# A change to a kernel

A Trainium2 kernel in raw Bass. Each change is traced through the code before it is run; then its result is given, and at the end why.

## The inputs

From the reference program:

~~~python
kernel_name = 'mk_decoder_preln_d4_seqx_r8_9e159d'
~~~

The reference program's inputs, by name, type and shape:

~~~text
x: float32 [8, 256, 128]
ctx_1024: float32 [8, 64, 128]
mask_1xSxS2_if1: int32 [1, 256, 64]
L0_attn_Wq: float32 [128, 128]
L0_attn_Wk: float32 [128, 128]
L0_attn_Wv: float32 [128, 128]
L0_attn_Wo: float32 [128, 128]
L0_attn_norm_w: float32 [16]
L0_xattn_Wq: float32 [128, 128]
L0_xattn_bq: float32 [128]
L0_xattn_Wk: float32 [128, 128]
L0_xattn_bk: float32 [128]
L0_xattn_Wv: float32 [128, 128]
L0_xattn_bv: float32 [128]
L0_xattn_Wo: float32 [128, 128]
L0_xattn_bo: float32 [128]
L0_ffn_weight: float32 [128, 128]
L0_ffn_bias: float32 [128]
L1_attn_W_kv: float32 [128, 32]
L1_attn_g_kv: float32 [32]
L1_attn_W_kdec: float32 [32, 128]
L1_attn_W_vdec: float32 [32, 128]
L1_attn_W_q: float32 [128, 64]
L1_attn_W_qdec: float32 [64, 128]
L1_attn_W_krope: float32 [128, 512]
L1_attn_W_qrope: float32 [64, 512]
L1_attn_W_o: float32 [128, 128]
L1_ffn_centroids: float32 [16, 128]
L1_ffn_expert_biases: float32 [16]
L1_ffn_Wr: float32 [16, 128, 128]
L1_ffn_br: float32 [16, 128]
L1_ffn_Ws: float32 [2, 128, 128]
L1_ffn_bs: float32 [2, 128]
L2_attn_q_proj_weight: float32 [128, 128]
L2_attn_k_proj_weight: float32 [128, 128]
L2_attn_v_proj_weight: float32 [128, 128]
L2_attn_o_proj_weight: float32 [128, 128]
L2_xattn_Wq: float32 [128, 128]
L2_xattn_bq: float32 [128]
L2_xattn_Wk: float32 [128, 128]
L2_xattn_bk: float32 [128]
L2_xattn_Wv: float32 [128, 128]
L2_xattn_bv: float32 [128]
L2_xattn_Wo: float32 [128, 128]
L2_xattn_bo: float32 [128]
L2_ffn_router_w: float32 [64, 128]
L2_ffn_e_bias: float32 [64]
L2_ffn_gate_w: float32 [64, 128, 64]
L2_ffn_up_w: float32 [64, 128, 64]
L2_ffn_down_w: float32 [64, 64, 128]
L2_ffn_sh_gate_w: float32 [128, 256]
L2_ffn_sh_up_w: float32 [128, 256]
L2_ffn_sh_down_w: float32 [256, 128]
L3_attn_wq: float32 [128, 128]
L3_attn_wk: float32 [128, 128]
L3_attn_wv: float32 [128, 128]
L3_attn_wo: float32 [128, 128]
L3_attn_norm1_w: float32 [128]
L3_attn_norm2_w: float32 [128]
L3_attn_w1: float32 [512, 128]
L3_attn_w2: float32 [128, 512]
L3_attn_w3: float32 [512, 128]
L3_xattn_Wq: float32 [128, 128]
L3_xattn_bq: float32 [128]
L3_xattn_Aq: float32 [16, 128]
L3_xattn_Bq: float32 [128, 16]
L3_xattn_Wf: float32 [256, 128]
L3_xattn_bf: float32 [256]
L3_xattn_Af: float32 [16, 128]
L3_xattn_Bf: float32 [256, 16]
L3_xattn_Wp: float32 [128, 128]
L3_xattn_bp: float32 [128]
L3_xattn_Ap: float32 [16, 128]
L3_xattn_Bp: float32 [128, 16]
L3_ffn_Wr: float32 [8, 128]
L3_ffn_W1: float32 [8, 512, 128]
L3_ffn_b1: float32 [8, 512]
L3_ffn_W2: float32 [8, 128, 512]
L3_ffn_b2: float32 [8, 128]
~~~

## The kernel

This version passes the check below. Parts that the changes do not touch are left out, as marked.

~~~python
from contextlib import ExitStack, contextmanager
import numpy as np
# ... lines 3 to 8 stand in the diff
ACT = mybir.ActivationFunctionType
X = mybir.AxisListType.X
ds = bass.ds
P = 128
B = 8
S = 256
T = S // P
TILES = B * T
C = 64
NEG = -1.0e30
LN_EPS = 1e-5
class Steps:
    def __init__(self, eng, sem, turn, per_turn):
        self.eng, self.sem, self.turn, self.per_turn, self.n = eng, sem, turn, per_turn, 0
    def done(self, instruction):
        instruction.then_inc(self.sem, 1)
        self.n += 1
    def settle(self):
        self.eng.wait_ge(self.sem, self.turn * self.per_turn + self.n)
    def close(self):
        assert self.n == self.per_turn, (self.n, self.per_turn)
@contextmanager
def layer(nc, name):
    with ExitStack() as own:
        sems = []
        def sem(what):
            sems.append(own.enter_context(nc.semaphore(f"{name}_{what}")))
            return sems[-1]
        def sb(what, shape, dtype=F32):
            return own.enter_context(nc.sbuf_tensor(f"{name}_{what}", shape, dtype))
# ... lines 39 to 50 left out
    for _ in range(3):
# ... lines 52 to 59 left out
    own = Steps(dve, sem, 0, NORM_STEPS)
# ... lines 61 to 88 left out
def linear_attention(nc, net):
    H, D, G = 8, 16, 2
    J = H // G
    w = net.weights["L0_attn"]
    ident, tril_kq = net.ident, net.tril_kq
    ps = net.psum
    with layer(nc, "l0a") as (sem, sb):
        h = sb("h", [P, T, P])
        h_ready, norm_step = sem("h_ready"), sem("norm_step")
        hT = sb("hT", [P, S])
# ... lines 99 to 128 left out
            def _(pool):
                pool.memset(qT[:], 0.0).then_inc(cleared, 1)
                pool.memset(v1[:], 0.0).then_inc(cleared, 1)
                pool.wait_ge(cleared, 2)
                pool.memset(v1[:, :, :, D:D + 1], 1.0).then_inc(cleared, 1)
# ... lines 134 to 245 left out
    def turn(b, behind=True, ahead=True):
        for lead, step in steps:
# ... lines 248 to 250 left out
    for lead, step in steps:
        if lead > 0:
            step(0)
    turn(0, behind=False)
# ... lines 255 to 257 left out
    for lead, step in steps:
        if lead < 0:
            step(B - 1)
def is_first(b):
    return isinstance(b, int) and b == 0
# ... lines 263 to 276 left out
        self.net, self.w = net, net.weights[name]
# ... lines 278 to 280 left out
        self.hT = sb("hT", [P, S])
# ... lines 282 to 292 left out
        self.step, self.tok_ready = sem("prep_step"), sem("tok_ready")
        self.per_turn = 4 + (T + 3 if self.rope else 0)
# ... lines 295 to 322 left out
        own = Steps(dve, self.step, b, self.per_turn)
# ... lines 324 to 362 left out
def self_attention(nc, net, name, Projections, finish, finish_steps, before=None):
    w = net.weights[name]
    ident, ident_bf = net.ident, net.ident_bf
    ps = net.psum
# ... lines 367 to 384 left out
        tok_psum, operands = sem("tok_psum"), sem("operands")
# ... lines 386 to 399 left out
        def chunk(i):
            per = wide
            n, part = i // per, i % per
            pairs = PAIRS // per
            return n, part * pairs, pairs
# ... lines 405 to 505 left out
                def rows_turn(b):
                    pe.wait_ge(oT_ready, b + 1)
                    for t in range(T):
                        for g in range(4):
                            last = pe.transpose(oTT_ps[:, t, g * P:(g + 1) * P], oT[:, g, t * P:(t + 1) * P], ident)
                    last.then_inc(oTT_psum, 1)
# ... lines 512 to 579 left out
                def rows_turn(b):
                    dve.wait_ge(oTT_psum, b + 1)
                    ov = oTT_ps.rearrange("p t (h e) -> p (t h) e", e=32)
                    dve.reciprocal(rden[:], ov[:, :, D8:D8 + 1]).then_inc(inverted, 1)
                    dve.wait_ge(inverted, b + 1)
                    dve.tensor_tensor(o[:], ov[:, :, 0:D8], rden[:].to_broadcast([P, T * H16, D8]), ALU.mult).then_inc(on_ready, 1)
# ... lines 586 to 604 left out
def cross_attention(nc, net, name):
# ... lines 606 to 608 left out
    R = 16
    ident, ident_bf = net.ident, net.ident_bf
    ps = net.psum
    with layer(nc, name) as (sem, sb):
        norm_step, cleared = sem("norm_step"), sem("cleared")
        h, hT = sb("h", [P, T, P]), sb("hT", [P, S])
        low = sb("low", [R, B * C])
# ... lines 616 to 645 left out
        with nc.Block() as block:
# ... lines 647 to 670 left out
            def _(pe):
# ... lines 672 to 738 left out
                def rows_turn(b):
                    pe.wait_ge(oT_ready, b + 1)
                    for t in range(T):
                        for a in range(2):
                            last = pe.transpose(oTT_ps[:, (2 * t + a) * P:(2 * t + a + 1) * P], oT[:, a, t * P:(t + 1) * P], ident)
                    last.then_inc(oTT_psum, 1)
# ... lines 745 to 803 left out
            def _(dve):
# ... lines 805 to 812 left out
                def score_turn(b):
                    for t in range(T):
                        dve.wait_ge(s1_psum, T * b + t + 1)
                        dve.tensor_reduce(nmax[:, t, :], slot(t).rearrange("p a (h c) -> p (a h) c", c=C), X, ALU.max,
                                          negate=True).then_inc(s1_read, 1)
                    dve.wait_ge(s1_read, T * (b + 1))
                    split_maxima(dve, b, nmax, nrest, mparts, m_step, m_ready)
                def rows_turn(b):
                    dve.wait_ge(oTT_psum, b + 1)
                    ov = oTT_ps.rearrange("p (g e) -> p g e", e=32)
                    dve.reciprocal(rden[:], ov[:, :, 2 * D8:2 * D8 + 2]).then_inc(inverted, 1)
                    dve.wait_ge(inverted, b + 1)
                    dve.tensor_tensor(o[:], ov[:, :, 0:2 * D8].rearrange("p g (j d) -> p g j d", j=2),
                                      rden[:].unsqueeze(3).to_broadcast([P, T * PAIRS, 2, D8]), ALU.mult).then_inc(on_ready, 1)
# ... lines 827 to 834 left out
def l3_cross(nc, net):
# ... lines 836 to 849 stand in the diff
        self.found = sb("found", [P, T, 8])
        self.left = sb("left", [P, T, E + 8])
        self.taken = sb("taken", [P, T, E])
        self.weights = sb("weights", [P, T, E])
        if groups:
            self.best = sb("best", [P, T, groups, 8])
            self.gseen, self.gleft = sb("gseen", [P, T, groups + 8]), sb("gleft", [P, T, groups + 8])
# ... lines 857 to 869 stand in the diff
    def constants(self, pool):
        pool.memset(self.seen[:], -BIG).then_inc(self.set_up, 1)
        pool.memset(self.found[:], -BIG).then_inc(self.set_up, 1)
        if self.groups:
            pool.memset(self.gseen[:], -BIG).then_inc(self.set_up, 1)
# ... lines 875 to 897 stand in the diff
            own.settle()
            own.done(dve.tensor_tensor(self.gseen[:, :, 0:self.groups], self.best[:, :, :, 0], self.best[:, :, :, 1], ALU.add))
# ... lines 900 to 905 left out
            own.done(dve.tensor_tensor(grouped, grouped, self.open[:].unsqueeze(3).to_broadcast([P, T, self.groups, width]), ALU.mult))
            own.settle()
# ... lines 908 to 930 stand in the diff
            own.settle()
            own.done(dve.tensor_scalar(self.total[:], self.total[:], self.normed, None, ALU.add))
# ... lines 933 to 935 left out
            dve.tensor_tensor(self.weights[:], self.weights[:], self.total[:].unsqueeze(2).to_broadcast([P, T, E]),
                              ALU.mult).then_inc(self.routed, 1)
        else:
            dve.sem_inc(self.routed, 1)
        self.steps = own.n
# ... lines 941 to 952 stand in the diff
    ident = net.ident
    per_group = {"gated": 2, "gelu": 1, "linear": 1}[kind]
    N_GROUPS = E // per_group
    unit = {"gated": 3 * P, "gelu": 2 * P, "linear": P}[kind]
    y_ps = ps[:, 0:CHUNKS, :].rearrange("p a c -> p (a c)")
# ... lines 958 to 964 stand in the diff
            router = Router(name, w, E, take, groups, normed, sem, sb)
# ... lines 966 to 971 stand in the diff
            if E:
                @block.sync
                def _(sp):
                    sp.wait_ge(wT_ready, B)
                    sp.dma_start(net.scratch[0:E, :], wT[:]).then_inc(w_stored, 16)
                    sp.wait_ge(w_stored, 16)
            @block.gpsimd
# ... lines 979 to 991 stand in the diff
                        last = pe.transpose(hT_ps[:, t * P:(t + 1) * P], h[:, t, :], ident)
# ... lines 993 to 1015 stand in the diff
                if rows:
                    rows.scales(dve, norm_step)
                else:
# ... lines 1019 to 1055 stand in the diff
                def _(sp):
                    def load(group, k):
                        sp.dma_start(wt[k][:].unsqueeze(1), net.expert_dram[name][:, ds(group, 1), :]).then_inc(wt_loaded[k], 16)
                        for j in range(per_group):
                            part = P // per_group
                            sp.dma_start(spread[k][j * part:(j + 1) * part, :],
                                         net.scratch[ds(group * per_group + j, 1), :].partition_broadcast(part)
# ... lines 1063 to 1089 stand in the diff
                if kind == "linear":
# ... lines 1091 to 1216 stand in the diff
        tail_steps = RESIDUAL_STEPS + (1 if rows else 0)
        with nc.Block() as block:
            @block.tensor
            def _(pe):
                with pe.Fori(0, B) as b:
                    pe.wait_ge(yT_ready, b + 1)
                    pe.wait_ge(tail_step, tail_steps * b)
                    for t in range(T):
                        last = pe.transpose(rows_ps[:, t * P:(t + 1) * P], yT[:, t * P:(t + 1) * P], ident)
                    last.then_inc(y_psum, 1)
            @block.scalar
            def _(act):
                with act.Fori(0, B) as b:
                    act.wait_ge(y_psum, b)
                    if kind == "linear":
                        act.activation(yT[:], y_ps[:, ds(b * S, S)], ACT.Identity, bias=shared_bias[:]).then_inc(yT_ready, 1)
                    else:
                        act.copy(yT[:], y_ps[:, ds(b * S, S)]).then_inc(yT_ready, 1)
# ... lines 1235 to 1251 left out
def whole_cross(nc, net, name):
# ... lines 1253 to 1255 left out
    ident = net.ident
    ps = net.psum
    with layer(nc, name) as (sem, sb):
        norm_step = sem("norm_step")
        h, hT = sb("h", [P, T, P]), sb("hT", [P, S])
# ... lines 1261 to 1266 left out
        nmax, total = sb("nmax", [P, T]), sb("total", [P, T])
# ... lines 1268 to 1277 left out
        pT_ps, o_ps, y_ps = ps[0:C, 3, 0:S], ps[:, 4, 0:S], ps[:, 5, 0:T * P]
        last_use = o_psum if projected else y_psum
        with nc.Block() as block:
            @block.gpsimd
            def _(pool):
                if projected:
                    pool.wait_ge(v_ready, B)
                with pool.Fori(0, B) as b:
                    pool.wait_ge(last_use, b)
                    pool.tensor_copy(vb[:].unsqueeze(1), v[:, ds(b, 1), :]).then_inc(vb_ready, 1)
            @block.tensor
            def _(pe):
# ... lines 1290 to 1303 left out
                def query_turn(b):
                    if projected:
                        pe.wait_ge(hT_ready, b + 1)
                        pe.matmul(q_ps, w["Wq"], hT[:], start=True, stop=True).then_inc(q_psum, 1)
                def score_turn(b):
                    pe.wait_ge(q_ready if projected else hT_ready, b + 1)
                    for t in range(T):
                        last = pe.matmul(s_ps[:, t * C:(t + 1) * C], qT[:, t * P:(t + 1) * P], kT[:, ds(b * C, C)], start=True, stop=True)
                    last.then_inc(s_psum, 1)
# ... lines 1313 to 1319 stand in the diff
                    pe.wait_ge(vb_ready, b + 1)
                    pe.wait_ge(tail_step, tail_steps * b)
# ... lines 1322 to 1361 left out
            def _(dve):
# ... lines 1363 to 1375 left out
                def score_turn(b):
                    own = Steps(dve, s_step, b, 2)
                    dve.wait_ge(s_psum, b + 1)
                    scores = s_ps.rearrange("p (t c) -> p t c", t=T)
# ... lines 1380 to 1419 left out
def quantised_linear(nc, net):
    w = net.weights["L0_ffn"]
    ps = net.psum
    FP8_MAX = 448.0
    RMAX = bass.bass_isa.ReduceOp.max
    with layer(nc, "L0_ffn") as (sem, sb):
# ... lines 1426 to 1435 left out
        norm_step, h_ready, max_step, scale_step, amax_ready, all_ready = (
# ... lines 1437 to 1442 left out
            def _(pool):
                pool.wait_ge(amax_ready, 2)
                pool.partition_all_reduce(amax_all[:], amax[:], P, RMAX).then_inc(all_ready, 1)
# ... lines 1446 to 1457 left out
            def _(act):
                with act.Fori(0, B) as b:
                    act.wait_ge(hqT_psum, b + 1)
                    act.copy(hqT[:], hqT_ps).then_inc(hqT_ready, 1)
# ... lines 1462 to 1500 left out
class LowRankProjections:
    dtype = F32
    expands = 1
    Q_RANK, KV_RANK, ROPE = 64, 32, 32
# ... lines 1505 to 1508 left out
    def __init__(self, net, name, sem, sb, ps):
        self.net, self.w, self.ps = net, net.weights[name], ps
        R = self.Q_RANK + self.KV_RANK
        self.R = R
        self.h, self.hT, self.cT = sb("h", [P, T, P]), sb("hT", [P, S]), sb("cT", [P, S])
# ... lines 1514 to 1523 left out
        self.v_psum, self.v_ready, self.step = sem("v_psum"), sem("v_ready"), sem("prep_step")
# ... lines 1525 to 1578 left out
        own = Steps(dve, self.step, b, 4 + ROOT_STEPS)
# ... lines 1580 to 1623 left out
        net = self.net
        own = Steps(dve, sem, 0, 4 + ROOT_STEPS)
# ... lines 1626 to 1656 left out
        self.net, self.w = net, net.weights["L3_attn_ffn"]
    def scales(self, dve, sem):
        net = self.net
        own = Steps(dve, sem, 0, 8 + ROOT_STEPS)
# ... lines 1661 to 1693 left out
def prologue(nc, net, held):
    def keep(name, shape, dtype):
        return held.enter_context(nc.sbuf_tensor(name, shape, dtype))
    net.ident_bf = keep("ident_bf", [P, P], BF16)[:]
    net.late_keys, net.early_queries = keep("late_keys", [P, 4 * P], BF16), keep("early_queries", [P, 4 * P], BF16)
    net.late_context, net.early_rows = keep("late_context", [P, 8 * C], BF16), keep("early_rows", [P, 2 * C], BF16)
    net.of_head, net.of_pair = keep("of_head", [P, 16, P], BF16), keep("of_pair", [P, 8, P], BF16)
    net.ctx = keep("ctx", [P, B * C // P, P], F32)
    net.ctx_rows = keep("ctx_rows", [C, B, P], F32)
    net.ctxT = keep("ctxT", [P, B * C], F32)
    net.ctxT2 = keep("ctxT2", [P, B, 2 * C], F32)
    net.low2 = keep("low2", [16, B, 2 * C], F32)
    consts = net.weights["consts"]
    net.head_rows = consts["head_rows"]
# ... lines 1708 to 1711 left out
            def _(sp):
                sp.dma_start(net.ctx[:], net.ctx_dram.rearrange("(n p) d -> p n d", p=P)).then_inc(ctx_loaded, 16)
                sp.dma_start(net.ctx_rows[:], net.ctx_dram.rearrange("(b c) d -> c b d", c=C)).then_inc(ctx_loaded, 16)
# ... lines 1715 to 1717 left out
                pool.tensor_copy(net.ident_bf, consts["ident"]).then_inc(made, 1)
# ... lines 1719 to 1727 left out
            def _(pe):
                pe.wait_ge(net.loaded["consts"], 16)
                pe.wait_ge(ctx_loaded, 32)
                for n in range(B * C // P):
                    last = pe.transpose(net.psum[:, 0, n * P:(n + 1) * P], net.ctx[:, n, :], net.ident)
                last.then_inc(ctx_psum, 1)
            @block.scalar
            def _(act):
                act.wait_ge(ctx_psum, 1)
                act.copy(net.ctxT[:], net.psum[:, 0, :]).then_inc(ctx_ready, 1)
                act.wait_ge(ctx_ready, 1)
                for j in range(2):
                    act.copy(net.ctxT2[:, :, j * C:(j + 1) * C], net.ctxT[:].rearrange("p (b c) -> p b c", c=C)).then_inc(ctx_ready, 1)
            @block.vector
            def _(dve):
                dve.wait_ge(net.loaded["x"], 32)
                with dve.Fori(0, TILES) as n:
                    dve.bn_stats(net.stats[:, ds(n, 1), :], net.x[:, ds(n, 1), :]).then_inc(moments, 1)
def program(nc, inputs, fields, out, names=tuple(LAYERS)):
    with ExitStack() as held:
        class net:
            pass
        net.psum = held.enter_context(nc.psum_tensor("psum", [P, 8, 512], F32))
        net.x = held.enter_context(nc.sbuf_tensor("x", [P, TILES, P], F32))
        net.loaded = {}
        net.stats = held.enter_context(nc.sbuf_tensor("stats", [P, TILES, 6], F32))
        net.mean, net.var, net.rstd, net.norm_a, net.norm_b, net.norm_c, net.root2 = (
            held.enter_context(nc.sbuf_tensor(name, [P, TILES], F32))
            for name in ("mean", "var", "rstd", "norm_a", "norm_b", "norm_c", "root2"))
        net.y = held.enter_context(nc.sbuf_tensor("y", [P, TILES, P], F32))
        net.mask = held.enter_context(nc.sbuf_tensor("mask", [P, T, C], I32))
        net.loaded["mask"] = held.enter_context(nc.semaphore("loaded_mask"))
        nc.sync.dma_start(net.mask[:], inputs["mask"].rearrange("(t p) c -> p t c", p=P)).then_inc(net.loaded["mask"], 16)
        net.weights = {}
        packs = [n for n in fields if n == "consts" or {"L3_attn_ffn": "L3_attn"}.get(n, n) in names]
        tiles = {}
# ... lines 1764 to 1770 left out
        net.ident = net.weights["consts"]["ident"]
        net.tril_kq = net.weights["consts"]["tril_kq"]
        net.ctx_dram = inputs["ctx"]
        net.expert_dram = {n: inputs[f"{n}_experts"] for n in names if f"{n}_experts" in inputs}
        net.scratch = nc.dram_tensor("scratch", (64, B * S), F32, kind="Internal").ap()
# ... lines 1776 to 1786 left out
    spread = np.zeros((w.shape[0], heads, slot), w.dtype)
# ... lines 1788 to 1882 left out
        E, D, H = a["L2_ffn_gate_w"].shape
        up = [a[f"L2_ffn_{n}_w"].reshape(E // 2, 2, D, H).transpose(2, 0, 1, 3).reshape(D, E // 2, 2 * H) for n in ("gate", "up")]
        down = a["L2_ffn_down_w"].reshape(E // 2, 2 * H, D).transpose(1, 0, 2)
        return np.concatenate(up + [down], axis=2)
    if name == "L3_ffn":
        E, M, D = a["L3_ffn_W1"].shape
        up = a["L3_ffn_W1"].reshape(E, M // P, P, D).transpose(3, 0, 1, 2)
        down = a["L3_ffn_W2"].reshape(E, D, M // P, P).transpose(3, 0, 2, 1)
# ... lines 1891 to 1897 left out
    arrays, fields = {"x": a["x"].reshape(B * S, P), "ctx": a["ctx_1024"].reshape(B * C, P),
                      "mask": a["mask_1xSxS2_if1"].reshape(S, C)}, {}
# ... lines 1900 to 1902 left out
        at, fields[pack], columns = 0, {}, []
# ... lines 1904 to 1915 left out
    inputs = {n: nc.dram_tensor(f"in_{n}", v.shape, mybir.dt.from_np(v.dtype), kind="ExternalInput").ap() for n, v in arrays.items()}
# ... lines 1917 to 1923 left out
~~~

## The check

Each version is built for the chip and then run in the instruction-level simulator with its race detector on. The run must end, and the outputs must be finite and agree with the reference within bounds. A version can fail by a data race, a semaphore race, a deadlock, NaN or inf, wrong values, a read of memory that it has not written, or a refusal by the build. The simulator fills memory that was never written with NaN and refuses most reads of bytes that still belong to an earlier tile.

## Change 1, to the kernel above

~~~diff
--- before.py
+++ after.py
@@ -3,6 +3,7 @@
 import concourse.bass as bass
 from concourse import mybir
 F32 = mybir.dt.float32
+F32R = mybir.dt.float32r
 BF16 = mybir.dt.bfloat16
 I32 = mybir.dt.int32
 ALU = mybir.AluOpType
@@ -836,14 +837,18 @@
     cross_attention(nc, net, "L3_xattn")
 CHUNK = 512
 CHUNKS = B * S // CHUNK
+LAG = 2
+SPLIT_AT = 2
 BIG = 3.0e38
 class Router:
     def __init__(self, name, w, E, take, groups, normed, sem, sb):
         self.w, self.E, self.take, self.groups, self.normed = w, E, take, groups, normed
         self.bias = w["rbias"] if "rbias" in w else None
-        self.shift = sb("shift", [P, T])
-        self.raw = sb("raw", [P, T, E])
-        self.scores = sb("scores", [P, T, E])
+        self.mark = sb("mark", [P, 1])
+        self.shift = sb("shift", [P, TILES])
+        self.raw = sb("raw", [P, TILES, E])
+        self.scores = sb("scores", [P, TILES, E])
+        self.totals = sb("totals", [P, TILES])
         self.total = sb("total", [P, T])
         self.seen = sb("seen", [P, T, E + 8])
         self.top = sb("top", [P, T, 8])
@@ -857,13 +862,14 @@
             self.open = sb("open", [P, T, groups])
             self.shut = sb("shut", [P, T, groups])
         self.step, self.set_up = sem("router_step"), sem("router_set_up")
-        self.logits_psum, self.shifted, self.scored, self.routed = (
-            sem("logits_psum"), sem("shifted"), sem("scored"), sem("routed"))
+        self.logits_psum, self.raw_ready, self.shifted, self.scored, self.routed = (
+            sem("logits_psum"), sem("raw_ready"), sem("shifted"), sem("scored"), sem("routed"))
+        self.logits_read = self.scored if groups else self.raw_ready
         per = 2 * T + (take < 8) + 2
         if groups:
             per += 1 + T * groups + 1 + (2 * T + 1) + 4
         else:
-            per += 3
+            per += 2
         if normed is not None:
             per += 3
         self.per_turn = per
@@ -875,23 +881,39 @@
         self.n_constants = 3 if self.groups else 2
     def take_first(self, own, seen, left, n, width):
         dve = own.eng
+        dve.tensor_copy(self.mark[:], self.found[:, 0, 0:1])
         for t in range(T):
             own.done(dve.max(self.top[:, t, :], seen[:, t, 0:width]))
         own.settle()
         if n < 8:
             own.done(dve.tensor_copy(self.found[:, :, 0:n], self.top[:, :, 0:n]))
             own.settle()
+        dve.tensor_copy(self.mark[:], self.seen[:, 0, 0:1])
         for t in range(T):
             own.done(dve.match_replace(left[:, t, :], (self.found if n < 8 else self.top)[:, t, :], seen[:, t, :], BIG))
         own.settle()
-    def vector(self, dve, b, logits):
+    def shifts(self, dve, b, logits):
+        if self.groups:
+            return
+        dve.wait_ge(self.logits_psum, b + 1)
+        raw = self.raw[:, ds(b * T, T), :]
+        if self.bias is not None:
+            dve.tensor_tensor(raw, logits, self.bias.unsqueeze(1).to_broadcast([P, T, self.E]), ALU.add).then_inc(self.raw_ready, 1)
+        else:
+            dve.tensor_copy(raw, logits).then_inc(self.raw_ready, 1)
+        dve.wait_ge(self.raw_ready, b + 1)
+        dve.tensor_reduce(self.shift[:, ds(b * T, T)], raw, X, ALU.max, negate=True).then_inc(self.shifted, 1)
+    def vector(self, dve, b):
         own = Steps(dve, self.step, b, self.per_turn)
         E, seen = self.E, self.seen[:, :, 0:self.E]
+        scores = self.scores[:, ds(b * T, T), :]
+        dve.wait_ge(self.routed, b)
         if self.groups:
             dve.wait_ge(self.scored, b + 1)
-            own.done(dve.tensor_tensor(seen, self.scores[:], self.bias.unsqueeze(1).to_broadcast([P, T, E]), ALU.add))
+            own.done(dve.tensor_tensor(seen, scores, self.bias.unsqueeze(1).to_broadcast([P, T, E]), ALU.add))
             own.settle()
             width = E // self.groups
+            dve.tensor_copy(self.mark[:], self.seen[:, 0, 0:1])
             for t in range(T):
                 for g in range(self.groups):
                     own.done(dve.max(self.best[:, t, g, :], self.seen[:, t, g * width:(g + 1) * width]))
@@ -908,23 +930,16 @@
             own.done(dve.tensor_tensor(grouped, grouped, self.shut[:].unsqueeze(3).to_broadcast([P, T, self.groups, width]), ALU.add))
             own.settle()
         else:
-            dve.wait_ge(self.logits_psum, b + 1)
-            if self.bias is not None:
-                own.done(dve.tensor_tensor(self.raw[:], logits, self.bias.unsqueeze(1).to_broadcast([P, T, E]), ALU.add))
-                own.settle()
-            else:
-                own.done(dve.tensor_copy(self.raw[:], logits))
-                own.settle()
-            dve.tensor_reduce(self.shift[:], self.raw[:], X, ALU.max, negate=True).then_inc(self.shifted, 1)
             dve.wait_ge(self.scored, T * (b + 1))
-            own.done(dve.reciprocal(self.total[:], self.total[:]))
+            own.done(dve.reciprocal(self.total[:], self.totals[:, ds(b * T, T)]))
             own.settle()
-            own.done(dve.tensor_tensor(seen, self.scores[:], self.total[:].unsqueeze(2).to_broadcast([P, T, E]), ALU.mult))
+            own.done(dve.tensor_tensor(seen, scores, self.total[:].unsqueeze(2).to_broadcast([P, T, E]), ALU.mult))
             own.settle()
         self.take_first(own, self.seen[:], self.left[:], self.take, E)
         own.done(dve.tensor_scalar(self.taken[:], self.left[:, :, 0:E], BIG / 2, None, ALU.is_ge))
         own.settle()
-        own.done(dve.tensor_tensor(self.weights[:], self.taken[:], self.scores[:] if self.groups else seen, ALU.mult))
+        dve.wait_ge(self.wT_psum, b)
+        own.done(dve.tensor_tensor(self.weights[:], self.taken[:], scores if self.groups else seen, ALU.mult))
         own.settle()
         if self.normed is not None:
             own.done(dve.tensor_reduce(self.total[:], self.weights[:], X, ALU.add))
@@ -941,12 +956,13 @@
     def scalar(self, act, b, logits):
         if self.groups:
             act.wait_ge(self.logits_psum, b + 1)
-            act.activation(self.scores[:], logits, ACT.Sigmoid).then_inc(self.scored, 1)
+            act.activation(self.scores[:, ds(b * T, T), :], logits, ACT.Sigmoid).then_inc(self.scored, 1)
         else:
             act.wait_ge(self.shifted, b + 1)
             for t in range(T):
-                act.activation(self.scores[:, t, :], self.raw[:, t, :], ACT.Exp, bias=self.shift[:, t:t + 1],
-                               accum_out=self.total[:, t:t + 1]).then_inc(self.scored, 1)
+                n = ds(b * T + t, 1)
+                act.activation(self.scores[:, n, :], self.raw[:, n, :], ACT.Exp, bias=self.shift[:, n],
+                               accum_out=self.totals[:, n]).then_inc(self.scored, 1)
 def mixture(nc, net, name, E=0, take=0, groups=0, normed=None, M=1, kind="gated", shared=0, rows=None):
     w = net.weights[name]
     ps = net.psum
@@ -958,7 +974,14 @@
     def chunk(c):
         return slice(c * CHUNK, (c + 1) * CHUNK)
     with layer(nc, name) as (sem, sb):
-        hT_all = sb("hT_all", [P, B * S])
+        split = kind != "linear"
+        if split:
+            hT_high, hT_low = sb("hT_high", [P, B * S], F32R), sb("hT_low", [P, B * S], F32R)
+            if shared:
+                shared_high, shared_low = (sb(f"shared_{n}", [P, shared * unit], F32R) for n in ("high", "low"))
+        else:
+            hT_all = sb("hT_all", [P, B * S])
+        shared_split, high_ready = sem("shared_split"), sem("high_ready")
         h, hT = sb("h", [P, T, P]), sb("hT", [P, S])
         if E:
             wT = sb("wT", [E, B * S])
@@ -966,6 +989,8 @@
         norm_step, h_ready, hT_psum, hT_ready, all_ready = (
             sem("norm_step"), sem("h_ready"), sem("hT_psum"), sem("hT_ready"), sem("all_ready"))
         wT_psum, wT_ready, w_stored = sem("wT_psum"), sem("wT_ready"), sem("w_stored")
+        if E:
+            router.wT_psum = wT_psum
         hT_ps, logits_ps, wT_ps = ps[:, 0, 0:S], ps[:, 1, 0:T * E], ps[0:max(E, 1), 2, 0:S]
         logits = logits_ps.rearrange("p (t e) -> p t e", t=T) if E else None
         with nc.Block() as block:
@@ -979,13 +1004,23 @@
             def _(pool):
                 if E:
                     router.constants(pool)
+                if shared and split:
+                    pool.wait_ge(net.loaded[name], 16)
+                    pool.tensor_copy(shared_high[:], w["shared"]).then_inc(shared_split, 1)
+                    pool.wait_ge(shared_split, 1)
+                    pool.tensor_tensor(shared_low[:], w["shared"], shared_high[:], ALU.subtract).then_inc(shared_split, 1)
                 with pool.Fori(0, B) as b:
                     pool.wait_ge(hT_ready, b + 1)
-                    pool.tensor_copy(hT_all[:, ds(b * S, S)], hT[:]).then_inc(all_ready, 1)
+                    if split:
+                        pool.tensor_copy(hT_high[:, ds(b * S, S)], hT[:]).then_inc(high_ready, 1)
+                        pool.wait_ge(high_ready, b + 1)
+                        pool.tensor_tensor(hT_low[:, ds(b * S, S)], hT[:], hT_high[:, ds(b * S, S)], ALU.subtract).then_inc(all_ready, 1)
+                    else:
+                        pool.tensor_copy(hT_all[:, ds(b * S, S)], hT[:]).then_inc(all_ready, 1)
             @block.tensor
             def _(pe):
                 pe.wait_ge(net.loaded[name], 16)
-                with pe.Fori(0, B) as b:
+                def rows_turn(b):
                     pe.wait_ge(h_ready, T * (b + 1))
                     pe.wait_ge(hT_ready, b)
                     for t in range(T):
@@ -993,23 +1028,31 @@
                     last.then_inc(hT_psum, 1)
                     if E:
                         pe.wait_ge(hT_ready, b + 1)
+                        pe.wait_ge(router.logits_read, b)
                         for t in range(T):
                             last = pe.matmul(logits_ps[:, t * E:(t + 1) * E], hT[:, t * P:(t + 1) * P], w["router"], start=True, stop=True)
                         last.then_inc(router.logits_psum, 1)
-                        pe.wait_ge(router.routed, b + 1)
-                        for t in range(T):
-                            last = pe.transpose(wT_ps[:, t * P:(t + 1) * P], router.weights[:, t, :], ident)
-                        last.then_inc(wT_psum, 1)
+                def weights_turn(b):
+                    pe.wait_ge(router.routed, b + 1)
+                    pe.wait_ge(wT_ready, b)
+                    for t in range(T):
+                        last = pe.matmul(wT_ps[:, t * P:(t + 1) * P], router.weights[:, t, :], ident, start=True, stop=True)
+                    last.then_inc(wT_psum, 1)
+                in_turn(pe, [(1, rows_turn)] + [(0, weights_turn)] * bool(E))
             @block.scalar
             def _(act):
-                with act.Fori(0, B) as b:
+                def rows_turn(b):
                     act.wait_ge(hT_psum, b + 1)
                     act.wait_ge(all_ready, b)
+                    if E:
+                        act.wait_ge(router.logits_psum, b)
                     act.copy(hT[:], hT_ps).then_inc(hT_ready, 1)
                     if E:
                         router.scalar(act, b, logits)
-                        act.wait_ge(wT_psum, b + 1)
-                        act.copy(wT[:, ds(b * S, S)], wT_ps).then_inc(wT_ready, 1)
+                def weights_turn(b):
+                    act.wait_ge(wT_psum, b + 1)
+                    act.copy(wT[:, ds(b * S, S)], wT_ps).then_inc(wT_ready, 1)
+                in_turn(act, [(1, rows_turn)] + [(0, weights_turn)] * bool(E))
             @block.vector
             def _(dve):
                 dve.wait_ge(net.loaded[name], 16)
@@ -1019,37 +1062,61 @@
                     norm_scales(dve, net, norm_step)
                 if E:
                     dve.wait_ge(router.set_up, 3 if groups else 2)
-                with dve.Fori(0, B) as b:
+                def rows_turn(b):
                     dve.wait_ge(hT_psum, b)
                     if rows:
                         rows.rows(dve, b, h, h_ready)
                     else:
                         normalise(dve, net, b, h, h_ready)
                     if E:
-                        router.vector(dve, b, logits)
-                        assert router.steps == router.per_turn, (router.steps, router.per_turn)
-        wt = [sb(f"wt{k}", [P, M * unit + (M if kind == "gelu" else 0)]) for k in range(2)] if E else []
+                        router.shifts(dve, b, logits)
+                def weights_turn(b):
+                    router.vector(dve, b)
+                    assert router.steps == router.per_turn, (router.steps, router.per_turn)
+                in_turn(dve, [(1, rows_turn)] + [(0, weights_turn)] * bool(E))
+        biases = M if kind == "gelu" else 0
+        wt = [sb(f"wt{k}", [P, M * unit + biases]) for k in range(2)] if E else []
+        wt_high = [sb(f"wt_high{k}", [P, M * unit], F32R) for k in range(2)] if E and split else []
+        wt_low = [sb(f"wt_low{k}", [P, M * unit], F32R) for k in range(2)] if E and split else []
         spread = [sb(f"spread{k}", [P, B * S]) for k in range(2)] if E else []
-        gate = sb("gate", [P, 2, CHUNK])
-        act_out = sb("act_out", [P, 2, CHUNK])
-        hidden = sb("hidden", [P, 2, CHUNK])
+        gate = sb("gate", [P, CHUNKS, CHUNK])
+        act_out = sb("act_out", [P, CHUNKS, CHUNK])
+        hidden = sb("hidden", [P, CHUNKS, CHUNK])
+        if split:
+            hid_high, hid_low = sb("hid_high", [P, CHUNKS, CHUNK], F32R), sb("hid_low", [P, CHUNKS, CHUNK], F32R)
         wt_loaded = [sem(f"wt_loaded{k}") for k in range(2)]
+        wt_split = [sem(f"wt_split{k}") for k in range(2)]
         spread_loaded = [sem(f"spread_loaded{k}") for k in range(2)]
-        up_psum, gate_ready, act_ready, hidden_ready, down_done = (
-            sem("up_psum"), sem("gate_ready"), sem("act_ready"), sem("hidden_ready"), sem("down_done"))
+        up_psum, gate_ready, act_ready, hidden_ready, hid_high_ready, hid_low_ready, down_done = (
+            sem("up_psum"), sem("gate_ready"), sem("act_ready"), sem("hidden_ready"), sem("hid_high_ready"),
+            sem("hid_low_ready"), sem("down_done"))
         halves = sem("halves")
         shared_bias = sb("shared_bias", [P, 1])
         fixed = shared * CHUNKS
-        turn = 2 * M * CHUNKS
+        group_steps = M * CHUNKS
+        turn = 2 * group_steps
+        TURNS = N_GROUPS // 2
         gated = kind == "gated"
-        def two_back(s, n):
-            return s - 1 if fixed or n else s
-        def fields(k, m):
-            at = m * unit
-            return [wt[k][:, at + i * P:at + (i + 1) * P] for i in range(unit // P)]
+        operands_there = hid_low_ready if split else hidden_ready
+        n_parts = unit // P
+        def fields(tiles, m):
+            return [[t[:, (m * n_parts + i) * P:(m * n_parts + i + 1) * P] for t in tiles] for i in range(n_parts)]
+        def expert_fields(k, m):
+            return fields((wt_high[k], wt_low[k]) if split else (wt[k],), m)
         def shared_fields(m):
-            at = m * unit
-            return [w["shared"][:, at + i * P:at + (i + 1) * P] for i in range(unit // P)]
+            return fields((shared_high, shared_low) if split else (w["shared"],), m)
+        def product(pe, out, left, right, start, stop):
+            if len(left) == 1:
+                return pe.matmul(out, left[0], right[0], start=start, stop=stop, skip_group_check=True)
+            pe.matmul(out, left[0], right[0], start=start, stop=False, skip_group_check=True)
+            pe.matmul(out, left[1], right[0], start=False, stop=False, skip_group_check=True)
+            return pe.matmul(out, left[0], right[1], start=False, stop=stop, skip_group_check=True)
+        def turns(body):
+            body(0, True, False)
+            if TURNS > 2:
+                with body.eng.Fori(1, TURNS - 1) as i:
+                    body(i, False, False)
+            body(TURNS - 1, False, True)
         with nc.Block() as block:
             if E:
                 @block.sync
@@ -1063,27 +1130,34 @@
                                          ).then_inc(spread_loaded[k], 16)
                     for k in range(2):
                         load(k, k)
-                    with sp.Fori(0, N_GROUPS // 2 - 1) as i:
+                    with sp.Fori(0, TURNS - 1) as i:
                         for k in range(2):
-                            sp.wait_ge(down_done, fixed + i * turn + (k + 1) * M * CHUNKS)
+                            sp.wait_ge(hidden_ready, fixed + i * turn + (k + 1) * group_steps)
+                            if split:
+                                sp.wait_ge(wt_split[k], 2 * (i + 1))
+                            else:
+                                sp.wait_ge(down_done, fixed + i * turn + (k + 1) * group_steps)
                             load(2 * i + 2 + k, k)
             @block.tensor
             def _(pe):
                 pe.wait_ge(net.loaded[name], 16)
-                def up(s, operands, c):
+                if split and shared:
+                    pe.wait_ge(shared_split, 2)
+                inputs = [hT_high, hT_low] if split else [hT_all]
+                hiddens = [hid_high, hid_low] if split else [hidden]
+                def up(s, operands, c, wait):
                     if kind == "linear":
                         return
-                    if s is not None:
-                        pe.wait_ge(act_ready, s)
-                    p = c % 2
-                    last = pe.matmul(ps[:, 4 + p, :], operands[0], hT_all[:, chunk(c)], start=True, stop=True)
+                    if wait:
+                        pe.wait_ge(act_ready, s - 1)
+                    rows_in = [t[:, chunk(c)] for t in inputs]
+                    last = product(pe, ps[:, 4 + c % 2, :], operands[0], rows_in, True, True)
                     if gated:
-                        last = pe.matmul(ps[:, 6 + p, :], operands[1], hT_all[:, chunk(c)], start=True, stop=True)
+                        last = product(pe, ps[:, 6 + c % 2, :], operands[1], rows_in, True, True)
                     last.then_inc(up_psum, 1)
                 def down(s, operands, c, start, stop):
-                    pe.wait_ge(hidden_ready, s)
-                    pe.matmul(ps[:, c, :], operands[-1], hidden[:, c % 2, :], start=start, stop=stop,
-                              skip_group_check=True).then_inc(down_done, 1)
+                    pe.wait_ge(operands_there, s + 1)
+                    product(pe, ps[:, c, :], operands[-1], [t[:, c, :] for t in hiddens], start, stop).then_inc(down_done, 1)
                 if "ybias" in w:
                     for c in range(CHUNKS):
                         pe.matmul(ps[:, c, :], w["ybias"], wT[:, chunk(c)], start=True, stop=False, skip_group_check=True)
@@ -1091,126 +1165,153 @@
                     for c in range(CHUNKS):
                         pe.matmul(ps[:, c, :], ident, hT_all[:, chunk(c)], start=False, stop=False, skip_group_check=True)
                 started = "ybias" in w
-                n = 0
-                waiting = None
+                late = []
                 for m in range(shared):
                     for c in range(CHUNKS):
-                        up(n - 1 if n >= 2 else None, shared_fields(m), c)
-                        if waiting:
-                            down(*waiting)
-                        waiting = (n + 1, shared_fields(m), c, not started and m == 0, not E and m == shared - 1)
+                        n = m * CHUNKS + c
+                        up(n, shared_fields(m), c, n >= 2)
+                        late.append((n, shared_fields(m), c, not started and m == 0, not E and m == shared - 1))
+                        if len(late) > LAG:
+                            down(*late.pop(0))
+                if E:
+                    def body(i, first, last):
+                        s = fixed + i * turn
+                        if not first:
+                            late[:] = [(s - LAG + j, expert_fields(1, M - 1), CHUNKS - LAG + j, False, False) for j in range(LAG)]
+                        n = 0
+                        for k in range(2):
+                            if split:
+                                pe.wait_ge(wt_split[k], 2 * (i + 1))
+                            else:
+                                pe.wait_ge(wt_loaded[k], 16 * (i + 1))
+                            for m in range(M):
+                                for c in range(CHUNKS):
+                                    up(s + n, expert_fields(k, m), c, fixed or not first or n >= 2)
+                                    late.append((s + n, expert_fields(k, m), c, False, last and k == 1 and m == M - 1))
+                                    if len(late) > LAG:
+                                        down(*late.pop(0))
+                                    n += 1
+                    body.eng = pe
+                    turns(body)
+                for step in late:
+                    down(*step)
+            def all_steps(eng, step, loaded=(), split_next=None, close=None):
+                n = 0
+                if split_next:
+                    split_next(0, 0)
+                for m in range(shared):
+                    for c in range(CHUNKS):
+                        step(n, c, None, m, n)
                         n += 1
                 if E:
-                    def turn_steps(i, first):
-                        late = waiting if first else None
-                        s = fixed + i * turn
-                        before = (s, fields(1, M - 1), CHUNKS - 1, False, False)
-                        if late is None and not first:
-                            late = before
-                        n = 0
-                        for k in range(2):
-                            pe.wait_ge(wt_loaded[k], 16 * (i + 1))
-                            for m in range(M):
-                                for c in range(CHUNKS):
-                                    at = s + n
-                                    up(at - 1 if (fixed or not first or n >= 2) else None, fields(k, m), c)
-                                    if late:
-                                        down(*late)
-                                    late = (at + 1, fields(k, m), c, False, False)
-                                    n += 1
-                    turn_steps(0, True)
-                    with pe.Fori(1, N_GROUPS // 2) as i:
-                        turn_steps(i, False)
-                    s = fixed + N_GROUPS // 2 * turn
-                    down(s, fields(1, M - 1), CHUNKS - 1, False, True)
-                else:
-                    down(*waiting)
-            def all_steps(eng, step, loaded=()):
-                n = 0
-                for m in range(shared):
-                    for c in range(CHUNKS):
-                        step(n, n, None, m, c)
-                        n += 1
-                if E:
-                    with eng.Fori(0, N_GROUPS // 2) as i:
+                    def body(i, first, last):
                         n = 0
                         for k in range(2):
                             for sems, per in loaded:
                                 eng.wait_ge(sems[k], per * (i + 1))
                             for m in range(M):
                                 for c in range(CHUNKS):
-                                    step(fixed + i * turn + n, n, k, m, c)
+                                    step(fixed + i * turn + n, c, k, m, fixed + n if first else 4)
+                                    if split_next and m == M - 1 and c == SPLIT_AT and not (last and k == 1):
+                                        split_next(i + k, 1 - k)
                                     n += 1
+                    body.eng = eng
+                    turns(body)
+                if close:
+                    close(fixed + TURNS * turn if E else fixed)
+            def high_split(eng, copy):
+                def split_next(i, k):
+                    eng.wait_ge(wt_loaded[k], 16 * (i + 1))
+                    if not (is_first(i) and k == 0):
+                        eng.wait_ge(down_done, fixed + (i * 2 + k - 1) * group_steps)
+                    copy(wt_high[k][:], wt[k][:, 0:M * unit]).then_inc(wt_split[k], 1)
+                return split_next
+            def low_split(eng):
+                def split_next(i, k):
+                    eng.wait_ge(wt_split[k], 2 * i + 1)
+                    eng.tensor_tensor(wt_low[k][:], wt[k][:, 0:M * unit], wt_high[k][:], ALU.subtract).then_inc(wt_split[k], 1)
+                return split_next
             spread_there = ((spread_loaded, 16 * per_group),)
             @block.scalar
             def _(act):
-                def gated_step(s, n, k, m, c):
-                    p = c % 2
+                def high(s, c):
+                    act.wait_ge(hidden_ready, s + 1)
+                    act.copy(hid_high[:, c, :], hidden[:, c, :]).then_inc(hid_high_ready, 1)
+                def gated_step(s, c, k, m, n):
                     act.wait_ge(up_psum, s + 1)
-                    if k is not None or n >= 2:
-                        act.wait_ge(act_ready, s - 1)
-                    act.activation(gate[:, p, :], ps[:, 4 + p, :], ACT.Silu).then_inc(gate_ready, 1)
-                def gelu_step(s, n, k, m, c):
-                    p = c % 2
+                    act.activation(gate[:, c, :], ps[:, 4 + c % 2, :], ACT.Silu).then_inc(gate_ready, 1)
+                    if n >= 1:
+                        high(s - 1, (c - 1) % CHUNKS)
+                def gelu_step(s, c, k, m, n):
                     act.wait_ge(up_psum, s + 1)
-                    act.wait_ge(hidden_ready, two_back(s, n))
-                    act.activation(act_out[:, p, :], ps[:, 4 + p, :], ACT.Gelu,
+                    act.activation(act_out[:, c, :], ps[:, 4 + c % 2, :], ACT.Gelu,
                                    bias=wt[k][:, M * unit + m:M * unit + m + 1]).then_inc(act_ready, 1)
-                if gated:
-                    all_steps(act, gated_step)
-                elif kind == "gelu":
-                    all_steps(act, gelu_step, ((wt_loaded, 16),))
+                    if n >= 1:
+                        high(s - 1, (c - 1) % CHUNKS)
+                def close(s):
+                    high(s - 1, CHUNKS - 1)
+                if split:
+                    all_steps(act, gated_step if gated else gelu_step, (), high_split(act, act.copy) if E else None, close)
             @block.vector
             def _(dve):
-                def gated_step(s, n, k, m, c):
-                    p = c % 2
+                def low(s, c):
+                    dve.wait_ge(hid_high_ready, s + 1)
+                    dve.tensor_tensor(hid_low[:, c, :], hidden[:, c, :], hid_high[:, c, :], ALU.subtract).then_inc(hid_low_ready, 1)
+                def gated_step(s, c, k, m, n):
                     dve.wait_ge(gate_ready, s + 1)
                     if k is None:
-                        if n >= 2:
-                            dve.wait_ge(down_done, s - 1)
-                        dve.tensor_tensor(hidden[:, p, :], gate[:, p, :], ps[:, 6 + p, :], ALU.mult).then_inc(act_ready, 1)
+                        dve.tensor_tensor(hidden[:, c, :], gate[:, c, :], ps[:, 6 + c % 2, :], ALU.mult).then_inc(act_ready, 1)
                         dve.wait_ge(act_ready, s + 1)
                         dve.sem_inc(hidden_ready, 1)
                     else:
-                        dve.wait_ge(hidden_ready, s - 1)
-                        dve.tensor_tensor(act_out[:, p, :], gate[:, p, :], ps[:, 6 + p, :], ALU.mult).then_inc(act_ready, 1)
-                def gelu_step(s, n, k, m, c):
-                    p = c % 2
+                        dve.tensor_tensor(act_out[:, c, :], gate[:, c, :], ps[:, 6 + c % 2, :], ALU.mult).then_inc(act_ready, 1)
+                    if n >= 1:
+                        low(s - 1, (c - 1) % CHUNKS)
+                def close(s):
+                    low(s - 1, CHUNKS - 1)
+                def gelu_step(s, c, k, m, n):
                     dve.wait_ge(act_ready, s + 1)
-                    dve.wait_ge(down_done, two_back(s, n))
-                    dve.tensor_tensor(hidden[:, p, :], act_out[:, p, :], spread[k][:, chunk(c)], ALU.mult).then_inc(hidden_ready, 1)
-                def linear_step(s, n, k, m, c):
-                    p = c % 2
-                    if k is not None or n >= 2:
-                        dve.wait_ge(down_done, s - 1)
+                    dve.tensor_tensor(hidden[:, c, :], act_out[:, c, :], spread[k][:, chunk(c)], ALU.mult).then_inc(hidden_ready, 1)
+                def linear_step(s, c, k, m, n):
+                    if n >= 4:
+                        dve.wait_ge(down_done, s - 3)
                     if k is None:
-                        dve.tensor_scalar(hidden[:, p, :], hT_all[:, chunk(c)], 1.0 / shared, None, ALU.mult).then_inc(hidden_ready, 1)
+                        dve.tensor_scalar(hidden[:, c, :], hT_all[:, chunk(c)], 1.0 / shared, None, ALU.mult).then_inc(hidden_ready, 1)
                     else:
-                        dve.tensor_tensor(hidden[:, p, :], hT_all[:, chunk(c)], spread[k][:, chunk(c)], ALU.mult).then_inc(hidden_ready, 1)
+                        dve.tensor_tensor(hidden[:, c, :], hT_all[:, chunk(c)], spread[k][:, chunk(c)], ALU.mult).then_inc(hidden_ready, 1)
                 if kind == "linear":
                     dve.tensor_tensor(shared_bias[:], w["bs"][:, 0:1], w["bs"][:, 1:2], ALU.add).then_inc(halves, 1)
                     dve.wait_ge(halves, 1)
                     dve.tensor_scalar(shared_bias[:], shared_bias[:], 1.0 / shared, None, ALU.mult).then_inc(halves, 1)
                 if gated:
-                    all_steps(dve, gated_step)
+                    all_steps(dve, gated_step, (), low_split(dve) if E else None, close)
                 elif kind == "gelu":
-                    all_steps(dve, gelu_step, spread_there)
+                    all_steps(dve, gelu_step, spread_there, low_split(dve))
                 else:
                     all_steps(dve, linear_step, spread_there)
-            if gated and E:
-                @block.gpsimd
-                def _(pool):
-                    with pool.Fori(0, N_GROUPS // 2) as i:
+            @block.gpsimd
+            def _(pool):
+                if gated and E:
+                    pool.wait_ge(act_ready, fixed)
+                    def body(i, first, last):
                         n = 0
                         for k in range(2):
                             pool.wait_ge(spread_loaded[k], 16 * per_group * (i + 1))
                             for m in range(M):
                                 for c in range(CHUNKS):
-                                    s = fixed + i * turn + n
-                                    pool.wait_ge(act_ready, s + 1)
-                                    pool.wait_ge(down_done, s - 1)
-                                    pool.tensor_tensor(hidden[:, c % 2, :], act_out[:, c % 2, :], spread[k][:, chunk(c)], ALU.mult).then_inc(hidden_ready, 1)
+                                    pool.wait_ge(act_ready, fixed + i * turn + n + 1)
+                                    pool.tensor_tensor(hidden[:, c, :], act_out[:, c, :], spread[k][:, chunk(c)], ALU.mult).then_inc(hidden_ready, 1)
                                     n += 1
+                    body.eng = pool
+                    turns(body)
+                if kind == "gelu":
+                    def body(i, first, last):
+                        for n in range(turn):
+                            c = n % CHUNKS
+                            pool.wait_ge(hid_high_ready, fixed + i * turn + n + 1)
+                            pool.tensor_tensor(hid_low[:, c, :], hidden[:, c, :], hid_high[:, c, :], ALU.subtract).then_inc(hid_low_ready, 1)
+                    body.eng = pool
+                    turns(body)
         yT = sb("yT", [P, S])
         yT_ready, y_psum, tail_step = sem("yT_ready"), sem("y_psum"), sem("tail_step")
         rows_ps = ps[:, 4, 0:S]
@@ -1313,7 +1414,7 @@
                 def probs_turn(b):
                     pe.wait_ge(p_normed, b + 1)
                     for t in range(T):
-                        last = pe.transpose(pT_ps[:, t * P:(t + 1) * P], p[:, t, :], ident)
+                        last = pe.matmul(pT_ps[:, t * P:(t + 1) * P], p[:, t, :], ident, start=True, stop=True)
                     last.then_inc(pT_psum, 1)
                 def output_turn(b):
                     pe.wait_ge(pT_ready, b + 1)
~~~

### Trace

1. Hunks in order.
   - The `F32R` alias is added.
   - Router: `mark`; `shift`, `raw`, `scores` widened to `TILES`; `totals`; `raw_ready`, `logits_read`; non-group `per` drops from 3 to 2.
   - `take_first` gains copies into `mark`. `shifts` is split out of `vector`, and `scalar` indexes by tile.
   - `mixture`: `hT_high`/`hT_low`, `shared_high`/`shared_low`, and `in_turn` on PE, ACT and DVE with `rows_turn` leading by 1.
   - Expert block: `wt_high`/`wt_low`, `hid_high`/`hid_low`, buffers of four chunks, `LAG = 2`, `turns`, split helpers, rewritten waits on five engines.
   - `whole_cross`: a transpose becomes a matmul with `ident`.

2. Step counts. Non-group `vector`: reciprocal and `seen` product (2), T maxes, one `found` copy if `take < 8`, T replaces, `taken`, `weights`. That is 2T + (take<8) + 2 + 2, the new `per` when `normed` is None. The `mark` copies do not use `done`, so they are not counted. They read `found` and `seen`, set by `constants` behind `set_up` or settled earlier; nothing reads `mark`.

3. Can the row pipeline overwrite `hT`? ACT `rows_turn(b)` waits `hT_psum >= b+1`, `all_ready >= b`, `logits_psum >= b`. For b=1 the pool's low subtraction and PE's logits for 0 are done. Pool's high copy precedes that subtraction through `high_ready`. Closed for b=1 to 7.

4. Are the PSUM banks 0, 1, 2 kept apart? Bank 0: PE waits `hT_ready >= b` before new transposes. Bank 1: PE waits `logits_read >= b`; that is `raw_ready` from DVE without groups, `scored` from ACT with groups, each the only reader. Bank 2: `weights_turn` waits `wT_ready >= b`. All three readers are covered.

5. Router buffers. `raw`, `scores`, `shift` and `totals` have one slot per tile, so ACT at b+1 cannot strike `vector(b)`. `self.total` is now DVE only. `weights` is rewritten after `dve.wait_ge(self.wT_psum, b)`, hence after PE read turn b-1. `raw` to reduce is separated by `raw_ready`. No unordered pair here.

6. Does the skew deadlock? The body of `in_turn` is partly left out; the printed calls show step(0) for lead 1, then turns. DVE `rows_turn(1)` needs logits 1; PE gets there through h 1, ACT's `hT` copy 1 and pool turn 0. None needs `weights_turn(0)`, which follows on all three. No cycle.

7. Operands. `product` issues high·high, low·high, high·low with `start` only on the first, in one bank; both operands are F32R and N is 512. Per the Trainium skill's PSUM page, the flag clears only its own bank, and banks 4–7 and 0–3 are separate. The discarded low·low term is small. Pool operands are all SBUF. The weight matmul with `ident` gives weights.T, as the transpose did.

8. `up` on banks 4+c%2 and 6+c%2: step s waits `act_ready >= s-1`, so step s-2 has been consumed. Gated: DVE's product follows `gate_ready`; gelu: ACT itself. Steps 0 and 1 have no predecessor; with `fixed` the wait is always made. Good for s=2, a middle s, and the last.

9. Is `hid_low[c]` rewritten while PE still reads step s-4? There is no `down_done` wait. Gated `low(s)` runs in DVE step s+1 after `gate_ready >= s+2`, so `up(s+1)` completed. PE pops `down(s-2)` after `up(s)`, so `down(s-2)` precedes `up(s+1)`. The Trainium skill's TensorE page states that MATMULs complete in program order, so `down(s-4)` is finished. `close`: `low(S-1)` follows `up(S-1)`, behind `down(S-4)`; the need is S-5. Closed. `hid_high` has the same chain via `up_psum`.

10. `hidden[c]` and `act_out[c]`. Gated pool at s waits `act_ready >= s+1`; DVE issued `low(s-2)` before it, and VectorE is a strict FIFO by the PSUM page, so step s-4 was read. `act_out`: DVE at step s-1 waited `hid_high_ready >= s-1`, which follows pool's s-2. Gelu: DVE writes `hidden` at s while pool reads s-4. `act_ready` of s needs `up(s)`, issued after `down(s-3)`, which waited `hid_low_ready >= s-2`; pool's s-4 is done. These close too.

11. Expert weights. ACT `split_next(i,k)` waits `wt_loaded[k] >= 16(i+1)` and `down_done >= fixed + (2i+k-1)*group_steps`: the end of group 2i+k-2, the last reader of `wt_high[k]`. DVE waits `wt_split >= 2i+1`, then makes it 2i+2; PE waits `2(i+1)`. So `wt_low` inherits the `down_done` order. Each value has one incrementer, ordered.

12. Reload: sync waits `hidden_ready` through that group (spread and gelu bias done) and `wt_split[k] >= 2(i+1)`. For i=0, k=0 that is one group and value 2. The linear path keeps `down_done`. No early overwrite.

13. Does the split at c=2 deadlock? With M=1, ACT at step s0+2 needs `up(s0+2)`; `down(s0-1)` was issued after `up(s0+1)`, so the demanded `down_done` is coming. Its `hid_low` needs only DVE step s0. At the next group PE has issued all four ups, so ACT arrives. Last: `not (last and k == 1)` skips a load that does not exist.

14. Could `turns` run body 0 twice? Only with TURNS = 1. E is left out; `dve.max` fills eight values, so E under 8 is unlikely, and gated E=8 gives TURNS 2. `late[:]` is rebuilt from s-2 and s-1 with chunks 2 and 3, matching the previous body.

15. In the gated kind, `hidden_ready` has two incrementers when shared and experts are both present: DVE's last `sem_inc` precedes its next `act_ready`, which pool awaits. Ordered.

16. Space. Growth is about 8 KiB for `hT`, 12 for three buffers, 16 for hid tiles, plus split weights and the router's widened buffers. The weight packs are left out, so no total forms; this remains a risk.

17. Weighing: no fault is established. The riskiest access is the unguarded rewrite of `hid_low`, closed by `if len(late) > LAG: down(*late.pop(0))` before the next `up`. Remaining doubt lies in space and the F32R build rules. The forecast is a pass.

Verdict before the run: it passes the check (chance of passing: 79 in 100).

### Result

The version passed the check.

## Why change 1 passed

A near version failed with a data race:

~~~text
RaceCondition: Single-core race (core 0)
WRITE(L1_ffn_weights) without proper synchronization with prior op READ(L1_ffn_weights) which is PE instruction #2122, but this WRITE is only synchronized with PE instructions through #2121.
Prior Instruction I-2895 :  PE Matmult wait:S[L1_ffn_routed]>=R[PE_tmp_2885] out=[dt.float32@psum_set+1024:[[4096, 16], [1, 128]]] in=[dt.float32@w_consts_set:[[673, 128], [1, 128]], dt.float32@L1_ffn_weights_set:[[32, 128], [1, 16]]] start_tensor_calc=True stop_tensor_calc=True tile_size=(128, 32) tile_position=(0, 0)  layer=L1_ffn
[cut]
~~~

From that version to this one:

~~~diff
--- before.py
+++ after.py
@@ -908,4 +908,5 @@
         E, seen = self.E, self.seen[:, :, 0:self.E]
         scores = self.scores[:, ds(b * T, T), :]
+        dve.wait_ge(self.routed, b)
         if self.groups:
             dve.wait_ge(self.scored, b + 1)
@@ -938,4 +939,5 @@
         own.done(dve.tensor_scalar(self.taken[:], self.left[:, :, 0:E], BIG / 2, None, ALU.is_ge))
         own.settle()
+        dve.wait_ge(self.wT_psum, b)
         own.done(dve.tensor_tensor(self.weights[:], self.taken[:], scores if self.groups else seen, ALU.mult))
         own.settle()
@@ -988,4 +990,6 @@
             sem("norm_step"), sem("h_ready"), sem("hT_psum"), sem("hT_ready"), sem("all_ready"))
         wT_psum, wT_ready, w_stored = sem("wT_psum"), sem("wT_ready"), sem("w_stored")
+        if E:
+            router.wT_psum = wT_psum
         hT_ps, logits_ps, wT_ps = ps[:, 0, 0:S], ps[:, 1, 0:T * E], ps[0:max(E, 1), 2, 0:S]
         logits = logits_ps.rearrange("p (t e) -> p t e", t=T) if E else None
@@ -1031,4 +1035,5 @@
                 def weights_turn(b):
                     pe.wait_ge(router.routed, b + 1)
+                    pe.wait_ge(wT_ready, b)
                     for t in range(T):
                         last = pe.matmul(wT_ps[:, t * P:(t + 1) * P], router.weights[:, t, :], ident, start=True, stop=True)
~~~

The weak point is `self.weights`, which has one copy for all turns. With `rows_turn` one turn ahead, PE computes the logits of turn b before it reads the weights of turn b-1. A DVE wait that leads back to those logits therefore no longer covers that read. In the passing kernel the transposes of turn b-1 came before the logits of turn b in a single PE loop. The Trainium skill states that MATMULs complete in program order, so the logits wait protected `weights` there.

Here `dve.wait_ge(self.wT_psum, b)` stands directly before the product into `self.weights`. `wT_psum` is incremented by the last weights matmul of a turn, and `router.wT_psum = wT_psum` gives the router that semaphore.

The near version lacks both lines. Its message names a WRITE of `L1_ffn_weights` against the READ by PE #2122, a Matmult that waits on `L1_ffn_routed`, with the write ordered only through #2121. PSUM offset 1024 is bank 2, so this is the t=0 weights matmul; #2121 is likely the last logits matmul of the next turn. The rule comes from the code and the message: a rewrite by another engine needs a wait that follows the last read.

On a chip. No chip run of this version is shown, and a pass in the simulator leaves that open.

The trace in hindsight. The forecast was right. Step 5 decided it: it quotes `dve.wait_ge(self.wT_psum, b)` and places PE's read of turn b-1 before the rewrite, the pair that the near message names. Step 17 ranks `hid_low` as the riskiest access, while the near run failed at `weights`. Step 9 works out `hid_low` for the gated kind only; for gelu, pool waits `hid_high_ready`, which follows `up(s+1)`, so the same chain holds. Step 6 rests on the partly omitted `in_turn`, step 14 on a guess about E, and step 16 leaves the space total open. The pass settles space, the F32R build rules and deadlock for the build and simulator. The message's pitch of 32 with T = 2 gives E = 16 for `L1_ffn`.

To carry over. When a loop is skewed so that one engine issues the next turn's early work before the current turn's late reads, recheck each single-copy buffer: its rewrite needs a wait on a semaphore incremented by the last reader itself, as `wT_psum` is here, or by work that is known to follow that reader, as `up(s+1)` follows the read of `hid_low` in step 9.
